# A change to a kernel

A Trainium2 kernel in Tile. Each change is traced through the code before it is run; then its result is given, and at the end why.

## The inputs

From the reference program:

~~~python
kernel_name = 'mk_conv_preact_d2_conv_nhwc128_59e05d'
~~~

The reference program's inputs, by name, type and shape:

~~~text
x: float32 [1, 256, 256, 128]
L0_conv_kv_x: float32 [1, 256, 256, 128]
L0_conv_mask_bias: float32 [1, 256, 1, 1, 256]
L0_conv_triangle_bias: float32 [1, 1, 4, 256, 256]
L0_conv_wq: float32 [4, 32, 128]
L0_conv_wk: float32 [4, 32, 128]
L0_conv_wv: float32 [4, 32, 128]
L0_conv_wg: float32 [4, 32, 128]
L0_conv_bg: float32 [4, 32]
L0_conv_wo: float32 [128, 128]
L0_conv_bo: float32 [128]
L1_conv_in_proj_w: float32 [512, 128]
L1_conv_conv_w: float32 [256, 1, 3, 3]
L1_conv_conv_b: float32 [256]
L1_conv_x_proj_w: float32 [4, 40, 256]
L1_conv_dt_proj_w: float32 [4, 256, 8]
L1_conv_dt_proj_b: float32 [4, 256]
L1_conv_A_logs: float32 [1024, 16]
L1_conv_Ds: float32 [1024]
L1_conv_norm_g: float32 [256]
L1_conv_norm_b: float32 [256]
L1_conv_out_proj_w: float32 [128, 256]
~~~

## The kernel

This version passes the check below. Parts that the changes do not touch are left out, as marked.

~~~python
from contextlib import ExitStack
import concourse.bass as bass
import concourse.tile as tile
from concourse import mybir
from concourse.masks import make_identity
from concourse._compat import with_exitstack
F32 = mybir.dt.float32
AF = mybir.ActivationFunctionType
ALU = mybir.AluOpType
AX = mybir.AxisListType
PSUM = bass.MemoryType.PSUM
DRAM = bass.MemoryType.DRAM
P = 128
N = 256
C = 128
NB = N // P
H, CH = 4, 32
RG = 4
EPS = 1e-5
D = 256
ND = D // P
ST = 16
R = 8
K = 4
LR = 4
T = LR * N
NCHK = N // LR
QT = T // 512
TB = T // P
GS = 8
def _group_norm_scale(nc, pool, psum, stats, gmat, eps, tag):
    mv = pool.tile([P, 2], F32, tag="gn_mv", name=f"mv_{tag}")
    nc.vector.bn_aggr(mv, stats)
    ps = psum.tile([P, 512], F32, tag="m", name=f"gps_{tag}")
    nc.tensor.matmul(ps[:, 0:1], gmat, mv[:, 0:1], start=True, stop=True)
# ... lines 36 to 38 left out
    nc.vector.tensor_sub(dlt[:, 0:1], mv[:, 0:1], mr[:, 0:1])
    nc.vector.tensor_mul(dlt[:, 0:1], dlt[:, 0:1], dlt[:, 0:1])
    nc.vector.tensor_add(dlt[:, 0:1], dlt[:, 0:1], mv[:, 1:2])
    ps2 = psum.tile([P, 512], F32, tag="m", name=f"gps2_{tag}")
    nc.tensor.matmul(ps2[:, 0:1], gmat, dlt[:, 0:1], start=True, stop=True)
    nc.vector.tensor_scalar(dlt[:, 1:2], ps2[:, 0:1], eps, None, ALU.add)
# ... lines 45 to 47 left out
def _normalise(nc, out, in_, mr):
    nc.vector.tensor_scalar(out, in_, mr[:, 0:1], mr[:, 1:2], ALU.subtract, ALU.mult)
def _layer0(tc, ctx, const, ident, gmat, vec, a, x1):
# ... lines 51 to 53 left out
    NG = N // RG
    BPG = RG * NB
    keep = ctx.enter_context(tc.tile_pool(name="l0keep", bufs=1))
    ld = ctx.enter_context(tc.tile_pool(name="l0ld", bufs=3))
    wk = ctx.enter_context(tc.tile_pool(name="l0wk", bufs=2))
    hp = ctx.enter_context(tc.tile_pool(name="l0head", bufs=5))
    ps_s = ctx.enter_context(tc.tile_pool(name="l0ps_s", bufs=3, space=PSUM))
    ps_m = ctx.enter_context(tc.tile_pool(name="l0ps_m", bufs=5, space=PSUM))
    def tokens(src, g):
        return src[g * RG : (g + 1) * RG].rearrange("r (b p) c -> p (r b) c", p=P)
    wT = {}
    for w in ("wq", "wk", "wv", "wg", "wo"):
        raw = ld.tile([P, C], F32, tag="wraw", name=f"raw_{w}")
        src = a[f"L0_conv_{w}"]
        nc.sync.dma_start(raw, src if w == "wo" else src.rearrange("h d c -> (h d) c"))
        pt = ps_m.tile([P, 512], F32, tag="m", name=f"pt_{w}")
        nc.tensor.transpose(pt[:, 0:P], raw, ident)
        wT[w] = keep.tile([P, P], F32, tag=w, name=f"{w}T")
        nc.scalar.copy(wT[w], pt[:, 0:P])
# ... lines 73 to 77 left out
    tri = keep.tile([P, NB, H, N], F32, tag="tri", name="tri")
    for b in range(NB):
# ... lines 80 to 83 left out
    st0 = keep.tile([P, N * N // 512, 6], F32, tag="st0", name="st0")
    for g in range(NG):
        xt = ld.tile([P, BPG, C], F32, tag="xt", name=f"xs_{g}")
        nc.sync.dma_start(xt, tokens(x, g))
        for j in range(BPG // 4):
            pt = ps_m.tile([P, 512], F32, tag="m", name=f"xsp_{g}_{j}")
            for i in range(4):
                nc.tensor.transpose(pt[:, i * P : (i + 1) * P], xt[:, 4 * j + i, :], ident)
            nc.vector.bn_stats(st0[:, g * (BPG // 4) + j, :], pt)
    mr0 = _group_norm_scale(nc, const, ps_m, st0.rearrange("p s f -> p (s f)"), gmat, EPS, "x")
    st1 = keep.tile([P, N * N // 512, 6], F32, tag="st1", name="st1")
    scale = 1.0 / float(CH) ** 0.5
    def project(g, st):
        xt = ld.tile([P, BPG, C], F32, tag="xt", name=f"xt_{g}")
        nc.sync.dma_start(xt, tokens(x, g))
        kt = ld.tile([P, BPG, C], F32, tag="kt", name=f"kt_{g}")
        nc.sync.dma_start(kt, tokens(kv, g))
        mk = ld.tile([P, RG, N], F32, tag="mk", name=f"mk_{g}")
        msrc = a["L0_conv_mask_bias"][0, g * RG : (g + 1) * RG, 0, 0, :]
        nc.sync.dma_start(mk, msrc.partition_broadcast(P))
        yield
        xn = wk.tile([P, RG * N], F32, tag="xn", name=f"xn_{g}")
        kvT = wk.tile([P, RG * N], F32, tag="kvT", name=f"kvT_{g}")
        for j in range(BPG // 4):
            cols = slice(j * 512, (j + 1) * 512)
            pt = []
            for src in (xt, kt):
                pt.append(ps_m.tile([P, 512], F32, tag="m", name=f"tp_{g}_{j}"))
                for i in range(4):
                    nc.tensor.transpose(pt[-1][:, i * P : (i + 1) * P], src[:, 4 * j + i, :], ident)
            yield
            _normalise(nc, xn[:, cols], pt[0], mr0)
            nc.scalar.copy(kvT[:, cols], pt[1])
        qT = wk.tile([P, RG * N], F32, tag="qT", name=f"qT_{g}")
        kT = wk.tile([P, RG * N], F32, tag="kT", name=f"kT_{g}")
        gT = wk.tile([P, RG * N], F32, tag="gT", name=f"gT_{g}")
        v = wk.tile([P, BPG, C], F32, tag="v", name=f"v_{g}")
        for j in range(BPG // 4):
            cols = slice(j * 512, (j + 1) * 512)
            pq = ps_m.tile([P, 512], F32, tag="m", name=f"pq_{g}_{j}")
            nc.tensor.matmul(pq, wT["wq"], xn[:, cols], start=True, stop=True)
            pk = ps_m.tile([P, 512], F32, tag="m", name=f"pk_{g}_{j}")
            nc.tensor.matmul(pk, wT["wk"], kvT[:, cols], start=True, stop=True)
            yield
            nc.vector.tensor_scalar(qT[:, cols], pq, scale, None, ALU.mult)
            nc.scalar.copy(kT[:, cols], pk)
        pend = []
        for j in range(BPG // 4):
            pv = ps_m.tile([P, 512], F32, tag="m", name=f"pv_{g}_{j}")
# ... lines 133 to 138 left out
            pend.append(pv)
        yield
        for j, pv in enumerate(pend):
            nc.scalar.copy(v[:, 4 * j : 4 * j + 4, :].rearrange("p t e -> p (t e)"), pv)
        pend = []
        for j in range(BPG // 4):
            pg = ps_m.tile([P, 512], F32, tag="m", name=f"pg_{g}_{j}")
            nc.tensor.matmul(pg, wT["wg"], xn[:, j * 512 : (j + 1) * 512], start=True, stop=True)
            pend.append(pg)
        yield
        for j, pg in enumerate(pend):
            nc.scalar.activation(gT[:, j * 512 : (j + 1) * 512], pg, AF.Sigmoid, bias=vec["bg"])
        x1t = wk.tile([P, BPG, C], F32, tag="x1t", name=f"x1t_{g}")
        st.update(xt=xt, mk=mk, qT=qT, kT=kT, gT=gT, v=v, x1t=x1t)
    def scores(g, r, h, st, row):
        if h == 0:
            row["rs"] = hp.tile([P, NB, H], F32, tag="rs", name=f"rs_{g}_{r}")
            bias = wk.tile([P, NB * H, N], F32, tag="bias", name=f"bias_{g}_{r}")
            nc.gpsimd.tensor_tensor(
                bias, tri.rearrange("p b h k -> p (b h) k"),
                st["mk"][:, r : r + 1, :].to_broadcast([P, NB * H, N]), ALU.add,
            )
            row["bias"] = bias.rearrange("p (b h) k -> p b h k", h=H)
        hs = slice(h * CH, (h + 1) * CH)
        s_ps = ps_s.tile([P, NB, N], F32, tag="s", name=f"s_{g}_{r}_{h}")
        for b in range(NB):
            nc.tensor.matmul(
                s_ps[:, b, :],
                st["qT"][hs, r * N + b * P : r * N + (b + 1) * P],
                st["kT"][hs, r * N : (r + 1) * N],
                start=True, stop=True,
            )
        s = hp.tile([P, NB, N], F32, tag="s", name=f"ss_{g}_{r}_{h}")
        nc.vector.tensor_tensor(s, s_ps, row["bias"][:, :, h, :], ALU.add)
        nm = hp.tile([P, NB], F32, tag="nm", name=f"nm_{g}_{r}_{h}")
        nc.vector.tensor_reduce(nm, s, AX.X, ALU.max, negate=True)
        for b in range(NB):
            nc.scalar.activation(
                s[:, b, :], s[:, b, :], AF.Exp, bias=nm[:, b : b + 1],
# ... lines 178 to 180 left out
    def turn(g, r, h, row):
        s = row.pop(h)
        pT = ps_s.tile([P, NB, N], F32, tag="s", name=f"pT_{g}_{r}_{h}")
        for kb in range(NB):
            for b in range(NB):
                nc.tensor.transpose(
                    pT[:, kb, b * P : (b + 1) * P], s[:, b, kb * P : (kb + 1) * P], ident
                )
        e = hp.tile([P, NB, N], F32, tag="e", name=f"e_{g}_{r}_{h}")
        if h % 2 == 0:
            nc.vector.tensor_copy(e, pT)
        else:
            nc.scalar.copy(e, pT)
        row[("e", h)] = e
    def product(g, r, h, st, row):
        if h == 0:
            row["po"] = ps_m.tile([P, NB, C], F32, tag="m", name=f"po_{g}_{r}")
        e, po = row.pop(("e", h)), row["po"]
        hs = slice(h * CH, (h + 1) * CH)
        for b in range(NB):
            for kb in range(NB):
                nc.tensor.matmul(
                    po[:, b, hs],
                    e[:, kb, b * P : (b + 1) * P],
                    st["v"][:, r * NB + kb, hs],
                    start=kb == 0, stop=kb == NB - 1,
                )
    def end_row(g, r, st, row):
        xt, gT, x1t, rs, po = st["xt"], st["gT"], st["x1t"], row["rs"], row["po"]
        nc.vector.reciprocal(rs, rs)
        o = hp.tile([P, NB, C], F32, tag="o", name=f"o_{g}_{r}")
        nc.vector.tensor_tensor(
            o.rearrange("p b (h d) -> p (b h) d", h=H),
            po.rearrange("p b (h d) -> p (b h) d", h=H),
            rs.rearrange("p b h -> p (b h)").unsqueeze(2).to_broadcast([P, NB * H, CH]),
            ALU.mult,
        )
        yield
        pot = ps_m.tile([P, N], F32, tag="m", name=f"pot_{g}_{r}")
        for b in range(NB):
            nc.tensor.transpose(pot[:, b * P : (b + 1) * P], o[:, b, :], ident)
        yield
        og = hp.tile([P, N], F32, tag="og", name=f"og_{g}_{r}")
        nc.vector.tensor_tensor(og, pot, gT[:, r * N : (r + 1) * N], ALU.mult)
        yield
        pout = ps_m.tile([P, NB, C], F32, tag="m", name=f"pout_{g}_{r}")
        for b in range(NB):
            nc.tensor.matmul(pout[:, b, :], og[:, b * P : (b + 1) * P], wT["wo"], start=True, stop=False)
            nc.tensor.matmul(pout[:, b, :], ones, bo, start=False, stop=True)
        yield
        nc.vector.tensor_tensor(
            x1t[:, r * NB : (r + 1) * NB, :], pout, xt[:, r * NB : (r + 1) * NB, :], ALU.add
        )
        if r < RG - 1:
            return
        nc.gpsimd.dma_start(tokens(x1, g), x1t)
        yield
        for j in range(BPG // 4):
            pt = ps_m.tile([P, 512], F32, tag="m", name=f"x1p_{g}_{j}")
            for i in range(4):
                nc.tensor.transpose(pt[:, i * P : (i + 1) * P], x1t[:, 4 * j + i, :], ident)
            yield
            nc.vector.bn_stats(st1[:, g * (BPG // 4) + j, :], pt)
    units = [(g, r, h) for g in range(NG) for r in range(RG) for h in range(H)]
    AHEAD = 3
    groups = [{} for _ in range(NG)]
    rows = {}
    running = {}
    def drain(gen):
        for _ in gen:
            pass
    running["project"] = project(0, groups[0])
    tails = []
    for i in range(len(units) + AHEAD):
        if i < len(units):
            g, r, h = units[i]
            if r == 0 and h == 0:
                drain(running["project"])
                running["project"] = project(g + 1, groups[g + 1]) if g + 1 < NG else iter(())
            if h == 0:
                rows[g, r] = {}
            scores(g, r, h, groups[g], rows[g, r])
        if i >= AHEAD - 1 and i - AHEAD + 1 < len(units):
            g, r, h = units[i - AHEAD + 1]
            turn(g, r, h, rows[g, r])
        if i >= AHEAD:
            g, r, h = units[i - AHEAD]
            product(g, r, h, groups[g], rows[g, r])
            if h == H - 1:
                for t in tails:
                    drain(t)
                tails = [end_row(g, r, groups[g], rows.pop((g, r)))]
        for t in (*tails, running["project"]):
            next(t, None)
    for t in tails:
        drain(t)
    return _group_norm_scale(nc, const, ps_m, st1.rearrange("p s f -> p (s f)"), gmat, EPS, "x1")
# ... lines 278 to 283 stand in the diff
    wz = const.tile([P, ND, P], F32, tag="wz", name="wz")
    xpw = const.tile([P, K, ND, R + 2 * ST], F32, tag="xpw", name="xpw")
    dtw = const.tile([R, K, ND, P], F32, tag="dtw", name="dtw")
    dD = const.tile([P, ND, P], F32, tag="dD", name="dD")
    woT = const.tile([P, ND, C], F32, tag="woT", name="woT")
    negA = const.tile([P, K * ND, ST], F32, tag="negA", name="negA")
    eps = const.tile([P, 1], F32, tag="eps", name="eps")
    nc.vector.memset(eps, EPS)
    nmr = const.tile([P, 1], F32, tag="nmr", name="nmr")
    nc.vector.tensor_scalar(nmr, mr[:, 0:1], mr[:, 1:2], -1.0, ALU.mult, ALU.mult)
    with tc.tile_pool(name="l1w", bufs=2) as wp, tc.tile_pool(name="l1wps", bufs=4, space=PSUM) as wps:
        def transposed(dst, src, rows):
            pt = wps.tile([P, 512], F32, tag="w", name="wt_ps")
            nc.tensor.transpose(pt[0 : src.shape[1], 0:rows], src, ident[0:rows, 0:rows])
            nc.scalar.copy(dst, pt[0 : src.shape[1], 0:rows])
        win = wp.tile([P, 2 * ND, C], F32, tag="win", name="win")
        nc.sync.dma_start(win, a["L1_conv_in_proj_w"].rearrange("(j p) c -> p j c", p=P))
        cw = wp.tile([P, ND, 9], F32, tag="cw", name="cw")
        nc.sync.dma_start(cw, a["L1_conv_conv_w"].rearrange("(j p) o u v -> p j (o u v)", p=P))
        for j in range(ND):
            for t in range(9):
                wt = wp.tile([P, C], F32, tag="wt", name=f"wt_{j}_{t}")
                nc.vector.tensor_scalar(wt, win[:, j, :], cw[:, j, t : t + 1], None, ALU.mult)
                transposed(wtap[:, j, t, :], wt, P)
            transposed(wz[:, j, :], win[:, ND + j, :], P)
        xraw = wp.tile([R + 2 * ST, K, D], F32, tag="xraw", name="xraw")
        nc.sync.dma_start(xraw, a["L1_conv_x_proj_w"].rearrange("k r d -> r k d"))
        draw = wp.tile([P, K * ND, R], F32, tag="draw", name="draw")
        nc.sync.dma_start(draw, a["L1_conv_dt_proj_w"].rearrange("k (j p) r -> p (k j) r", p=P))
        oraw = wp.tile([C, D], F32, tag="oraw", name="oraw")
        nc.sync.dma_start(oraw, a["L1_conv_out_proj_w"])
        for j in range(ND):
            transposed(woT[:, j, :], oraw[:, j * P : (j + 1) * P], C)
            for k in range(K):
                transposed(xpw[:, k, j, :], xraw[:, k, j * P : (j + 1) * P], R + 2 * ST)
                transposed(dtw[:, k, j, :], draw[:, k * ND + j, :], P)
        araw = wp.tile([P, K * ND, ST], F32, tag="araw", name="araw")
        nc.sync.dma_start(araw, a["L1_conv_A_logs"].rearrange("(j p) s -> p j s", p=P))
        nc.scalar.activation(araw, araw, AF.Exp)
        nc.vector.tensor_scalar(negA, araw, -1.0, None, ALU.mult)
        dsum = wp.tile([P, ND], F32, tag="dsum", name="dsum")
        nc.vector.tensor_reduce(
            dsum, vec["D"].rearrange("p (k j) -> p j k", j=ND), AX.X, ALU.add
        )
        for j in range(ND):
            nc.vector.tensor_scalar(dD[:, j, :], ident, dsum[:, j : j + 1], None, ALU.mult)
# ... lines 330 to 337 stand in the diff
    ps_m = ctx.enter_context(tc.tile_pool(name="l1ps_m", bufs=2, space=PSUM))
    def bank(name):
        return ps_m.tile([P, 512], F32, tag="m", name=name)
    def view(t, order):
        return t if order == 0 else t.rearrange("h w c -> w h c")
    def tok(t, order, r0, r1):
        return view(t, order)[r0:r1].rearrange("r (b p) c -> p r b c", p=P)
    def load_tokens(dst, src, order, r0, r1):
        for b in range(NB):
            nc.sync.dma_start(dst[:, 0 : r1 - r0, b, :], tok(src, order, r0, r1)[:, :, b, :])
    work = [(k, k % 2, c) for k in (0, 2, 1, 3) for c in range(NCHK)]
    hst = [const.tile([P, ND, ST], F32, tag=f"hst{k}", name=f"hst{k}") for k in range(K)]
    for k in range(K):
        nc.vector.memset(hst[k], 0.0)
    xn = const.tile([P, LR + 2, N + 2], F32, tag="xn", name="xn")
    nc.gpsimd.memset(xn, 0.0)
    live = {}
# ... lines 355 to 366 stand in the diff
            xt = p1.tile([P, LR + 1, NB, C], F32, tag="xt", name=f"xt1_{i}")
            load_tokens(xt, x1, o, r0, r1)
            if c == 0:
                nc.gpsimd.memset(xn[:, 0, :], 0.0)
            else:
# ... lines 372 to 379 stand in the diff
                pend = []
                for j, nr in two:
                    pt = bank(f"xtp_{i}_{j}")
                    for q in range(nr):
                        for b in range(NB):
                            nc.tensor.transpose(
                                pt[:, q * N + b * P : q * N + (b + 1) * P], xt[:, j + q, b, :],
# ... lines 387 to 400 stand in the diff
                    pc = bank(f"cv_{i}_{j}_{q}")
# ... lines 402 to 432 stand in the diff
            for j in range(ND):
                nc.tensor.matmul(
                    pq[0 : R + 2 * ST, :], xpw[:, k, j, :], xc[:, j, q * 512 : (q + 1) * 512],
# ... lines 436 to 450 stand in the diff
                pd = bank(f"dp_{i}_{j}_{q}")
                nc.tensor.matmul(
# ... lines 453 to 501 stand in the diff
            for u in range(4):
                nc.tensor.transpose(
# ... lines 504 to 516 stand in the diff
                for u in range(4):
                    nc.tensor.transpose(
# ... lines 519 to 673 stand in the diff
    const = ctx.enter_context(tc.tile_pool(name="const", bufs=1))
    dram = ctx.enter_context(tc.tile_pool(name="dram", bufs=1, space=DRAM))
    x1 = dram.tile([N, N, C], F32, tag="x1", name="x1_d")
    ident = const.tile([P, P], F32, tag="ident", name="ident")
    make_identity(nc, ident)
    gmat = const.tile([P, P], F32, tag="gmat", name="gmat")
    nc.gpsimd.memset(gmat, 0.25)
    g3 = gmat.rearrange("p (g s) -> p g s", s=4)
    nc.gpsimd.affine_select(
        out=g3, in_=g3, compare_op=ALU.is_ge, fill=0.0, base=0,
        pattern=[[-4, P // 4], [0, 4]], channel_multiplier=1,
    )
    nc.gpsimd.affine_select(
        out=g3, in_=g3, compare_op=ALU.is_ge, fill=0.0, base=3,
        pattern=[[4, P // 4], [0, 4]], channel_multiplier=-1,
    )
    rows = [
        ("bg", a["L0_conv_bg"].rearrange("h d -> (h d)").unsqueeze(0)),
        ("dt_b", a["L1_conv_dt_proj_b"].rearrange("k (j p) -> (k j) p", p=P)),
        ("D", a["L1_conv_Ds"].rearrange("(j p) -> j p", p=P)),
        ("norm_g", a["L1_conv_norm_g"].rearrange("(j p) -> j p", p=P)),
        ("norm_b", a["L1_conv_norm_b"].rearrange("(j p) -> j p", p=P)),
        ("conv_b", a["L1_conv_conv_b"].rearrange("(j p) -> j p", p=P)),
    ]
    n_rows = sum(src.shape[0] for _, src in rows)
    vecs = const.tile([P, n_rows], F32, tag="vecs", name="vecs")
    vec = {}
    with tc.tile_pool(name="vraw", bufs=1) as vp, tc.tile_pool(name="vps", bufs=1, space=PSUM) as vps:
        raw = vp.tile([n_rows, P], F32, tag="raw", name="vraw")
        at = 0
        for name, src in rows:
            n = src.shape[0]
            nc.sync.dma_start(raw[at : at + n, :], src)
            vec[name] = vecs[:, at : at + n]
            at += n
        pt = vps.tile([P, 512], F32, tag="v", name="vt_ps")
        nc.tensor.transpose(pt[:, 0:n_rows], raw, ident[0:n_rows, 0:n_rows])
        nc.scalar.copy(vecs, pt[:, 0:n_rows])
    with ExitStack() as l0:
        mr1 = _layer0(tc, l0, const, ident, gmat, vec, a, x1)
    _layer1(tc, ctx, const, dram, ident, vec, mr1, a, x1, out[0])
_INS = [
    "x", "L0_conv_kv_x", "L0_conv_mask_bias", "L0_conv_triangle_bias", "L0_conv_wq", "L0_conv_wk",
    "L0_conv_wv", "L0_conv_wg", "L0_conv_bg", "L0_conv_wo", "L0_conv_bo", "L1_conv_in_proj_w",
    "L1_conv_conv_w", "L1_conv_conv_b", "L1_conv_x_proj_w", "L1_conv_dt_proj_w",
    "L1_conv_dt_proj_b", "L1_conv_A_logs", "L1_conv_Ds", "L1_conv_norm_g", "L1_conv_norm_b",
    "L1_conv_out_proj_w",
]
def kernel(**inputs):
# ... lines 723 to 729 left out
    for name in _INS:
        v = _np.ascontiguousarray(inputs[name])
        arrays[f"in_{name}_dram"] = v
        args[name] = nc.dram_tensor(
            f"in_{name}_dram", v.shape, _mybir.dt.from_np(v.dtype), kind="ExternalInput"
        ).ap()
    out = nc.dram_tensor("out_0_dram", (1, N, N, C), F32, kind="ExternalOutput").ap()
# ... lines 737 to 740 left out
~~~

## The check

Each version is built for the chip and then run in the instruction-level simulator with its race detector on. The run must end, and the outputs must be finite and agree with the reference within bounds. A version can fail by a data race, a semaphore race, a deadlock, NaN or inf, wrong values, a read of memory that it has not written, or a refusal by the build. The simulator fills memory that was never written with NaN and refuses most reads of bytes that still belong to an earlier tile. Tile gives a tile its slot at its first write; tiles of one tag take their slots in the order in which the code first writes them, while other ready work may be reordered; a deadlock over slots is found when the kernel is built.

## Change 1, to the kernel above

~~~diff
--- before.py
+++ after.py
@@ -278,6 +278,7 @@
 def _layer1(tc, ctx, const, dram, ident, vec, mr, a, x1, out):
     nc = tc.nc
     xc_d = [dram.tile([NCHK, P, ND, T], F32, tag=f"xc{o}", name=f"xc_d{o}") for o in range(2)]
+    xcT_d = dram.tile([N, N, D], F32, tag="xcT", name="xcT_d")
     yrow_d = dram.tile([N, N, D], F32, tag="yrow", name="yrow_d")
     ycol_d = dram.tile([N, N, D], F32, tag="ycol", name="ycol_d")
     wtap = const.tile([P, ND, 9, P], F32, tag="wtap", name="wtap")
@@ -330,8 +331,8 @@
     p1 = ctx.enter_context(tc.tile_pool(name="l1p1", bufs=1))
     p2 = ctx.enter_context(tc.tile_pool(name="l1p2", bufs=2))
     p3 = ctx.enter_context(tc.tile_pool(name="l1p3", bufs=3))
-    p4 = ctx.enter_context(tc.tile_pool(name="l1p4", bufs=4))
     ring = ctx.enter_context(tc.tile_pool(name="l1ring", bufs=GS))
+    scaled = ctx.enter_context(tc.tile_pool(name="l1sc", bufs=5))
     bcd = ctx.enter_context(tc.tile_pool(name="l1bcd", bufs=3, space=DRAM))
     ps_s = ctx.enter_context(tc.tile_pool(name="l1ps_s", bufs=2, space=PSUM))
     ps_y = ctx.enter_context(tc.tile_pool(name="l1ps_y", bufs=1, space=PSUM))
@@ -355,12 +356,23 @@
     def chunk(i):
         k, o, c = work[i]
         return k, o, (c if k < 2 else NCHK - 1 - c)
+    SU = ND * ST
+    total = SU * len(work)
+    def token_rows(dst, r0):
+        return dst[r0 : r0 + LR].rearrange("r (b p) d -> p (r b) d", p=P)
     def prep(i):
         k, o, cc = chunk(i)
-        fwd = k < 2
-        w = {}
+        w = {"ready": False}
         live[i] = w
-        if fwd:
+        def new_xc():
+            w["xc"] = p1.tile([P, ND, T], F32, tag="xc", name=f"xc_{i}")
+            return w["xc"]
+        def turned(dst, src, name):
+            pt = bank(name)
+            for u in range(4):
+                nc.tensor.transpose(pt[:, u * P : (u + 1) * P], src(u), ident)
+            return lambda: nc.scalar.copy(dst, pt.rearrange("p (u c) -> p u c", c=P) if len(dst.shape) == 3 else pt)
+        if k == 0:
             c = cc
             r0 = 0 if c == 0 else c * LR + 1
             r1 = N if c == NCHK - 1 else (c + 1) * LR + 1
@@ -372,8 +384,7 @@
                 nc.gpsimd.tensor_copy(xn[:, 0:2, :], xn[:, LR : LR + 2, :])
             if c == NCHK - 1:
                 nc.gpsimd.memset(xn[:, LR + 1, :], 0.0)
-            yield
-            yield
+            yield (-8, False)
             base = r0 - (c * LR - 1)
             groups = [(j, min(2, r1 - r0 - j)) for j in range(0, r1 - r0, 2)]
             for two in (groups[0:2], groups[2:]):
@@ -387,14 +398,13 @@
                                 ident,
                             )
                     pend.append((base + j, nr, pt))
-                yield
+                yield (-7, False)
                 for r, nr, pt in pend:
                     nc.scalar.activation(
                         xn[:, r : r + nr, 1 : N + 1],
                         pt[:, 0 : nr * N].rearrange("p (r n) -> p r n", n=N),
                         AF.Identity, bias=nmr, scale=mr[:, 1:2],
                     )
-            xc = None
             for j in range(ND):
                 pend = []
                 for q in range(QT):
@@ -402,31 +412,46 @@
                     for t in range(9):
                         u, v = divmod(t, 3)
                         nc.tensor.matmul(
-                            pc,
-                            wtap[:, j, t if o == 0 else 3 * v + u, :],
-                            xn[:, 2 * q + u : 2 * q + u + 2, v : v + N],
+                            pc, wtap[:, j, t, :], xn[:, 2 * q + u : 2 * q + u + 2, v : v + N],
                             start=t == 0, stop=t == 8,
                         )
-                        if t % 3 == 2:
-                            yield
+                        if t % 3 == 2 and (q, t) != (QT - 1, 8):
+                            yield (-6, False)
                     pend.append((q, pc))
-                if xc is None:
-                    xc = p1.tile([P, ND, T], F32, tag="xc", name=f"xc_{i}")
+                yield (0, True)
+                xc = w["xc"] if j else new_xc()
                 for q, pc in pend:
                     nc.scalar.activation(
                         xc[:, j, q * 512 : (q + 1) * 512], pc, AF.Silu,
                         bias=vec["conv_b"][:, j : j + 1],
                     )
-            yield
             nc.sync.dma_start(xc_d[o][cc], xc)
+            yield (10, False)
+        elif k == 1:
+            yield (0, False)
+            xc = new_xc()
+            for hh in range(2):
+                xs = p1.tile([P, 2, NB, D], F32, tag="xt", name=f"xs_{i}_{hh}")
+                load_tokens(xs, xcT_d, 1, cc * LR + 2 * hh, cc * LR + 2 * hh + 2)
+                yield (3 + 4 * hh, False)
+                pend = [
+                    turned(
+                        xc[:, j, hh * 512 : (hh + 1) * 512],
+                        lambda u: xs[:, u // NB, u % NB, j * P : (j + 1) * P],
+                        f"xsp_{i}_{hh}_{j}",
+                    )
+                    for j in range(ND)
+                ]
+                yield (4 + 4 * hh, False)
+                for f in pend:
+                    f()
+            nc.sync.dma_start(xc_d[o][cc], xc)
+            yield (10, False)
         else:
-            for _ in range(10):
-                yield
-            xc = p1.tile([P, ND, T], F32, tag="xc", name=f"xc_{i}")
+            yield (11 if k == 2 else 6, False)
+            xc = new_xc()
             nc.sync.dma_start(xc, xc_d[o][cc])
-            for _ in range(7):
-                yield
-        w["xc"] = xc
+            yield (14, False)
         px = []
         for q in range(QT):
             pq = bank(f"xp_{i}_{q}")
@@ -436,15 +461,14 @@
                     start=j == 0, stop=j == ND - 1,
                 )
             px.append(pq)
-        yield
+        yield (11, False)
         xd = p1.tile([R + 2 * ST, T], F32, tag="xd", name=f"xd_{i}")
         for q in range(QT):
             nc.scalar.copy(xd[:, q * 512 : (q + 1) * 512], px[q][0 : R + 2 * ST, :])
         bc = bcd.tile([2 * ST, T], F32, tag="bc", name=f"bc_{i}")
         nc.sync.dma_start(bc, xd[R : R + 2 * ST, :])
-        w["bc"] = bc.rearrange("(two n) t -> n two t", two=2)
-        dt = p2.tile([P, ND, T], F32, tag="dt", name=f"dt_{i}")
-        w["dt"] = dt
+        w["b"], w["c"] = bc[0:ST], bc[ST : 2 * ST]
+        w["dt"], w["dtu"] = [None] * ND, [None] * ND
         for j in range(ND):
             pend = []
             for q in range(QT):
@@ -453,49 +477,77 @@
                     pd, dtw[:, k, j, :], xd[0:R, q * 512 : (q + 1) * 512], start=True, stop=True
                 )
                 pend.append((q, pd))
-            yield
+            yield (12 if j == 0 else 21, True)
+            pool = p2 if j == 0 else p1
+            dt = pool.tile([P, T], F32, tag=f"dt{j}", name=f"dt_{i}_{j}")
+            w["dt"][j] = dt
+            b = vec["dt_b"][:, k * ND + j : k * ND + j + 1]
             for q, pd in pend:
                 cols = slice(q * 512, (q + 1) * 512)
-                b = vec["dt_b"][:, k * ND + j : k * ND + j + 1]
-                nc.scalar.activation(dt[:, j, cols], pd, AF.Softplus, bias=b)
-        yield
-        dtu = p2.tile([P, ND, T], F32, tag="dtu", name=f"dtu_{i}")
-        nc.gpsimd.tensor_tensor(dtu, dt, xc, ALU.mult)
-        w["dtu"] = dtu
-    def load_bc(i, n):
-        t = ring.tile([P, 2, T], F32, tag="bc", name=f"b_{i}_{n}")
-        nc.sync.dma_start(t, live[i]["bc"][n].partition_broadcast(P))
-        live[i]["b", n] = t
+                nc.scalar.activation(dt[:, cols], pd, AF.Softplus, bias=b)
+            yield (0, False)
+            dtu = pool.tile([P, T], F32, tag=f"dtu{j}", name=f"dtu_{i}_{j}")
+            w["dtu"][j] = dtu
+            nc.gpsimd.tensor_tensor(dtu, dt, xc[:, j, :], ALU.mult)
+            if j == 0:
+                yield (18, False)
+                pt = bank(f"btp_{i}")
+                for t in range(TB):
+                    nc.tensor.transpose(
+                        pt[:, t * (R + ST) : (t + 1) * (R + ST)],
+                        xd[0 : R + ST, t * P : (t + 1) * P], ident[0 : R + ST, 0 : R + ST],
+                    )
+                assert all(t[1] >= i for t in queue)
+                w["bT"] = p1.tile([P, TB, R + ST], F32, tag="bT", name=f"bT_{i}")
+                nc.scalar.copy(
+                    w["bT"].rearrange("p t n -> p (t n)"), pt[:, 0 : TB * (R + ST)]
+                )
+                w["dtuT"] = p1.tile([P, TB, D], F32, tag="dtuT", name=f"dtuT_{i}")
+            yield (19 if j == 0 else 23, False)
+            pend = [
+                turned(
+                    w["dtuT"][:, 4 * q : 4 * q + 4, j * P : (j + 1) * P],
+                    lambda u: dtu[:, (4 * q + u) * P : (4 * q + u + 1) * P],
+                    f"dtp_{i}_{j}_{q}",
+                )
+                for q in range(QT)
+            ]
+            if j == 0:
+                for f in pend:
+                    f()
+            else:
+                yield (24, False)
+                for f in pend:
+                    f()
+                w["ready"] = True
+        if k == 2:
+            for hh in range(2):
+                xs = p1.tile([P, 2 * NB, D], F32, tag="xt", name=f"xs_{i}_{hh}")
+                pend = [
+                    turned(
+                        xs[:, :, j * P : (j + 1) * P],
+                        lambda u: xc[:, j, (4 * hh + u) * P : (4 * hh + u + 1) * P],
+                        f"xsp_{i}_{hh}_{j}",
+                    )
+                    for j in range(ND)
+                ]
+                yield (25, False)
+                for f in pend:
+                    f()
+                r0 = cc * LR + 2 * hh
+                nc.sync.dma_start(
+                    xcT_d[r0 : r0 + 2].rearrange("r (b p) d -> p (r b) d", p=P), xs
+                )
     def finish(i):
         k, o, cc = chunk(i)
-        ys = live[i]["ys"]
         r0 = cc * LR
         if k != 3:
-            dst = yrow_d if k != 1 else ycol_d
-            nc.sync.dma_start(
-                dst[r0 : r0 + LR].rearrange("r (b p) d -> p (r b) d", p=P), ys
-            )
-            yield
+            yield (3, False)
+            nc.sync.dma_start(token_rows(yrow_d if k != 1 else ycol_d, r0), live[i]["ys"])
             return
         xt = p1.tile([P, LR + 1, NB, C], F32, tag="xt", name=f"xt3_{i}")
         load_tokens(xt, x1, 1, r0, r0 + LR)
-        yield
-        bs = p1.tile([P, TB, 6], F32, tag="bs", name=f"bs_{i}")
-        mv = p1.tile([P, TB, 2], F32, tag="mv", name=f"mv_{i}")
-        for t in range(TB):
-            nc.vector.bn_stats(bs[:, t, :], ys[:, t, :])
-            nc.vector.bn_aggr(mv[:, t, :], bs[:, t, :])
-            if t % 2 == 1:
-                yield
-        rstd = p1.tile([P, TB, 1], F32, tag="rstd", name=f"rstd_{i}")
-        nc.scalar.activation(rstd, mv[:, :, 1:2], AF.Ln, bias=eps)
-        nc.scalar.activation(rstd, rstd, AF.Exp, scale=-0.5)
-        yield
-        for t in range(TB):
-            nc.gpsimd.tensor_scalar(
-                ys[:, t, :], ys[:, t, :], mv[:, t, 0:1], rstd[:, t, :], ALU.subtract, ALU.mult
-            )
-        xf = xn.rearrange("p r n -> p (r n)")
+        yield (2, False)
         pend = []
         for g in range(2):
             pt = bank(f"x3p_{i}_{g}")
@@ -504,13 +556,45 @@
                     pt[:, u * P : (u + 1) * P], xt[:, 2 * g + u // NB, u % NB, :], ident
                 )
             pend.append(pt)
-        yield
+        yield (3, False)
+        xf = xn.rearrange("p r n -> p (r n)")
         for g, pt in enumerate(pend):
             nc.scalar.activation(
                 xf[:, g * 512 : (g + 1) * 512], pt, AF.Identity, bias=nmr, scale=mr[:, 1:2]
             )
-        yg = p1.tile([P, ND, T], F32, tag="yg", name=f"yg_{i}")
-        for j in range(ND):
+        ys = live[i]["ys"]
+        bs = p1.tile([P, TB, 6], F32, tag="bs", name=f"bs_{i}")
+        mv = p1.tile([P, TB, 2], F32, tag="mv", name=f"mv_{i}")
+        for t in range(TB):
+            nc.vector.bn_stats(bs[:, t, :], ys[:, t, :])
+            nc.vector.bn_aggr(mv[:, t, :], bs[:, t, :])
+            if t == TB // 2 - 1:
+                yield (4, False)
+        yield (5, True)
+        rstd = p1.tile([P, TB, 1], F32, tag="rstd", name=f"rstd_{i}")
+        nc.scalar.activation(rstd, mv[:, :, 1:2], AF.Ln, bias=eps)
+        nc.scalar.activation(rstd, rstd, AF.Exp, scale=-0.5)
+        yield (6, False)
+        mrs = p1.tile([P, TB, 1], F32, tag="mrs", name=f"mrs_{i}")
+        nc.vector.scalar_tensor_tensor(mrs, mv[:, :, 0:1], -1.0, rstd, ALU.mult, ALU.mult)
+        def gate(j):
+            pend = []
+            for q in range(QT):
+                pz = bank(f"z_{i}_{j}_{q}")
+                nc.tensor.matmul(
+                    pz, wz[:, j, :], xf[:, q * 512 : (q + 1) * 512], start=True, stop=True
+                )
+                pend.append((q, pz))
+            return pend
+        def opened(pend):
+            sz = p1.tile([P, T], F32, tag="sz", name=f"sz_{i}")
+            for q, pz in pend:
+                nc.scalar.activation(sz[:, q * 512 : (q + 1) * 512], pz, AF.Silu)
+            return sz
+        yg = wtap.rearrange("p j t c -> p (j t c)")[:, 0 : ND * T].rearrange(
+            "p (j t) -> p j t", j=ND
+        )
+        def normed(j):
             pend = []
             for q in range(QT):
                 pt = bank(f"yt_{i}_{j}_{q}")
@@ -519,155 +603,277 @@
                         pt[:, u * P : (u + 1) * P], ys[:, 4 * q + u, j * P : (j + 1) * P], ident
                     )
                 pend.append((q, pt))
-            yield
+            return pend
+        def scaled_shifted(j, pend):
             for q, pt in pend:
                 nc.scalar.activation(
                     yg[:, j, q * 512 : (q + 1) * 512], pt, AF.Identity,
                     bias=vec["norm_b"][:, j : j + 1], scale=vec["norm_g"][:, j : j + 1],
                 )
-        sz = p1.tile([P, ND, T], F32, tag="sz", name=f"sz_{i}")
-        for j in range(ND):
-            pend = []
-            for q in range(QT):
-                pz = bank(f"z_{i}_{j}_{q}")
-                nc.tensor.matmul(
-                    pz, wz[:, j, :], xf[:, q * 512 : (q + 1) * 512], start=True, stop=True
-                )
-                pend.append((q, pz))
-            yield
-            for q, pz in pend:
-                nc.scalar.activation(sz[:, j, q * 512 : (q + 1) * 512], pz, AF.Silu)
-        yield
-        nc.gpsimd.tensor_tensor(sz, sz, yg, ALU.mult)
-        yield
-        yield
+        z = gate(0)
+        yield (7, False)
+        for t in range(TB):
+            nc.scalar.activation(
+                ys[:, t, :], ys[:, t, :], AF.Identity, bias=mrs[:, t, :], scale=rstd[:, t, :]
+            )
+            if t == TB // 2 - 1:
+                yield (8, False)
+        yield (9, True)
+        sz = opened(z)
+        yg0 = normed(0)
+        yield (10, False)
+        scaled_shifted(0, yg0)
+        yield (11, False)
+        nc.gpsimd.tensor_tensor(yg[:, 0, :], yg[:, 0, :], sz, ALU.mult)
+        z = gate(1)
+        yield (12, True)
+        sz = opened(z)
+        yg1 = normed(1)
+        yield (14, False)
+        scaled_shifted(1, yg1)
+        yield (15, False)
+        nc.gpsimd.tensor_tensor(yg[:, 1, :], yg[:, 1, :], sz, ALU.mult)
+        yield (18, False)
+        pend = []
         for g in range(2):
             po = bank(f"out_{i}_{g}")
             for u in range(4):
                 t = 4 * g + u
                 for j in range(ND):
                     nc.tensor.matmul(
-                        po[:, u * P : (u + 1) * P], sz[:, j, t * P : (t + 1) * P], woT[:, j, :],
+                        po[:, u * P : (u + 1) * P], yg[:, j, t * P : (t + 1) * P], woT[:, j, :],
                         start=j == 0, stop=j == ND - 1,
                     )
-            yield
+            pend.append(po)
+        yield (20, False)
+        for g, po in enumerate(pend):
             rows = xt[:, 2 * g : 2 * g + 2, :, :].rearrange("p r b c -> p (r b c)")
             nc.vector.tensor_tensor(rows, rows, po, ALU.add)
-        yield
+        yield (22, False)
         for b in range(NB):
             nc.sync.dma_start(tok(out, 1, r0, r0 + LR)[:, :, b, :], xt[:, 0:LR, b, :])
     passes = ((0, 0), (0, 1), (1, 1), (1, 0))
-    steps = [(p, g, j, g * GS + m, m) for p, (g, j) in enumerate(passes) for m in range(GS)]
-    units = [(i, *s) for i in range(len(work)) for s in steps]
-    slot, inp = {}, {}
+    def at(u):
+        i, s = divmod(u, SU)
+        p, m = divmod(s, GS)
+        g, j = passes[p]
+        return i, p, g, j, g * GS + m, m
+    slot, decays, inp, states, prod, bt, ct, sc = {}, {}, {}, {}, {}, {}, {}, {}
+    bring = p3
+    def load_b(u):
+        i, p, g, j, n, m = at(u)
+        bt[u] = bring.tile([P, T], F32, tag="b", name=f"b_{u}")
+        nc.sync.dma_start(bt[u], live[i]["b"][n].partition_broadcast(P))
+    def load_c(i, n):
+        ct[i, n] = ring.tile([P, T], F32, tag="c", name=f"c_{i}_{n}")
+        nc.sync.dma_start(ct[i, n], live[i]["c"][n].partition_broadcast(P))
+    def new_slot(u):
+        slot[u] = ps_s.tile([P, T], F32, tag="s", name=f"s_{u}")
+        return slot[u]
     def decay(u):
-        i, p, g, j, n, m = units[u]
-        k = work[i][0]
-        slot[u] = ps_s.tile([P, T], F32, tag="s", name=f"dA_{i}_{n}_{j}")
+        i, p, g, j, n, m = at(u)
+        if u % 4 < 2:
+            decays[u] = new_slot(u)
+        else:
+            decays[u] = p2.tile([P, T], F32, tag="dA", name=f"dA_{u}")
         nc.scalar.activation(
-            slot[u], live[i]["dt"][:, j, :], AF.Exp, scale=negA[:, k * ND + j, n : n + 1]
+            decays[u], live[i]["dt"][j], AF.Exp,
+            scale=negA[:, work[i][0] * ND + j, n : n + 1],
         )
     def feed(u):
-        i, p, g, j, n, m = units[u]
-        inp[u] = p4.tile([P, T], F32, tag="bu", name=f"bu_{i}_{n}_{j}")
-        nc.gpsimd.tensor_tensor(
-            inp[u], live[i]["dtu"][:, j, :], live[i]["b", n][:, 0, :], ALU.mult
+        i, p, g, j, n, m = at(u)
+        inp[u] = p2.tile([P, T], F32, tag="bu", name=f"bu_{u}")
+        nc.gpsimd.tensor_tensor(inp[u], live[i]["dtu"][j], bt.pop(u), ALU.mult)
+    def scale_block(i, n, t):
+        assert live[i]["ready"], (i, n, [(d.base, d.on, d.gen.gi_frame.f_lineno) for d in sides])
+        if t == 0:
+            sc[i, n] = scaled.tile([P, TB, D], F32, tag="sc", name=f"sc_{i}_{n}")
+        nc.scalar.mul(
+            sc[i, n][:, t, :], live[i]["dtuT"][:, t, :], live[i]["bT"][:, t, R + n : R + n + 1]
         )
-    def add_tokens(y, src, j, start):
+    def feed_turned(u):
+        i, p, g, j, n, m = at(u)
+        assert not any(t[1:3] == (i, n) for t in queue)
+        inp[u] = new_slot(u)
+        for t in range(TB):
+            nc.tensor.transpose(
+                inp[u][:, t * P : (t + 1) * P], sc[i, n][:, t, j * P : (j + 1) * P], ident
+            )
+    def add_tokens(y, src, start):
         for q in range(QT):
             nc.tensor.matmul(
-                y[:, 4 * q : 4 * q + 4, :], ident, src[:, 4 * q : 4 * q + 4, j * P : (j + 1) * P],
+                y[:, 4 * q : 4 * q + 4, :], ident, src[:, 4 * q : 4 * q + 4, :],
                 start=start, stop=False,
             )
-    def unit(u, late, sides):
-        i, p, g, j, n, m = units[u]
+    def load_sum(i, j):
         k, o, cc = chunk(i)
-        fwd = k < 2
+        r0 = cc * LR
+        live[i]["yl"] = p1.tile([P, TB, P], F32, tag="yl", name=f"yl_{i}_{j}")
+        yl = live[i]["yl"].rearrange("p (r b) d -> p r b d", b=NB)
+        src = (ycol_d if k == 3 else yrow_d)[:, :, j * P : (j + 1) * P]
+        load_tokens(yl, src, 1 if k == 1 else 0, r0, r0 + LR)
+    late = []
+    def add_up(u):
+        i, p, g, j, n, m = at(u)
+        k = work[i][0]
         w = live[i]
-        if u + 1 < len(units):
-            decay(u + 1)
-        if u + 3 < len(units):
-            feed(u + 3)
-        while late:
-            late.pop()()
-        for s in sides:
-            next(s, None)
-        if m == 0 and p != 2:
-            w["y"] = ps_y.tile([P, TB, P], F32, tag="y", name=f"y_{i}_{p}")
-            if p == 3:
-                add_tokens(w["y"], w["part"], 0, True)
-            elif k == 0:
-                for t in range(TB):
-                    nc.tensor.matmul(
-                        w["y"][:, t, :], w["xc"][:, j, t * P : (t + 1) * P], dD[:, j, :],
-                        start=t % 4 == 0, stop=False,
-                    )
-        y = w["y"]
-        if m == 0 and p >= 2 and k != 0:
-            add_tokens(y, w["yl"], j, False)
-        first = m == 0 and p < 2 and k != 0
+        first = False
+        if m == 0:
+            if p != 2:
+                w["y"] = ps_y.tile([P, TB, P], F32, tag="y", name=f"y_{i}_{p}")
+                if p == 3:
+                    add_tokens(w["y"], w["part"], True)
+                elif k == 2:
+                    for t in range(TB):
+                        nc.tensor.matmul(
+                            w["y"][:, t, :], w["xc"][:, j, t * P : (t + 1) * P], dD[:, j, :],
+                            start=t % 4 == 0, stop=False,
+                        )
+                else:
+                    first = True
+            if p >= 2 and k != 0:
+                add_tokens(w["y"], w["yl"], False)
         last = m == GS - 1 and p != 1
-        a, b = slot.pop(u), inp.pop(u)
-        onpool = m % 4 == 1
-        h = b if onpool else a
-        eng = nc.gpsimd if onpool else nc.vector
-        rev = (lambda x: x) if fwd else (lambda x: x[:, ::-1])
-        nc.vector.tensor_tensor_scan(
-            rev(h), rev(a), rev(b), hst[k][:, j, n : n + 1], ALU.mult, ALU.add
-        )
-        end = T - 1 if fwd else 0
-        hc = p3.tile([P, T], F32, tag="hc", name=f"hc_{i}_{n}_{j}")
-        eng.tensor_tensor(hc, h, w["b", n][:, 1, :], ALU.mult)
-        nc.scalar.copy(hst[k][:, j, n : n + 1], h[:, end : end + 1])
+        hc = prod.pop(u)
         for t in range(TB):
             nc.tensor.matmul(
-                y[:, t, :], hc[:, t * P : (t + 1) * P], ident, is_transpose=True,
+                w["y"][:, t, :], hc[:, t * P : (t + 1) * P], ident, is_transpose=True,
                 start=first and t % 4 == 0, stop=last and t % 4 == 3,
             )
-        if p == 1:
-            load_bc(i, GS + m)
-        if p == 3 and i + 1 < len(work):
-            load_bc(i + 1, m)
-        if p == 0 and m == GS - 1 and k != 0:
-            w["yl"] = p1.tile([P, TB, D], F32, tag="yl", name=f"yl_{i}")
-            r0 = cc * LR
-            yl = w["yl"].rearrange("p (r b) d -> p r b d", b=NB)
-            if k == 1:
-                load_tokens(yl, yrow_d, 1, r0, r0 + LR)
-            else:
-                load_tokens(yl, yrow_d if k == 2 else ycol_d, 0, r0, r0 + LR)
         if last:
             def leave():
                 if p == 0:
                     w["part"] = p1.tile([P, TB, P], F32, tag="part", name=f"part_{i}")
-                    nc.scalar.copy(w["part"], y)
+                    nc.scalar.copy(w["part"], w["y"])
                     return
                 if p == 2:
                     w["ys"] = p1.tile([P, TB, D], F32, tag="ys", name=f"ys_{i}")
-                nc.scalar.copy(w["ys"][:, :, j * P : (j + 1) * P], y)
+                nc.scalar.copy(w["ys"][:, :, j * P : (j + 1) * P], w["y"])
             late.append(leave)
-    def drain(s):
-        for _ in s:
+    def scan(u):
+        i, p, g, j, n, m = at(u)
+        k = work[i][0]
+        rev = (lambda x: x) if k < 2 else (lambda x: x[:, ::-1])
+        a, b = decays.pop(u), inp.pop(u)
+        nc.vector.tensor_tensor_scan(
+            rev(b), rev(a), rev(b), hst[k][:, j, n : n + 1], ALU.mult, ALU.add
+        )
+        states[u] = b
+    def times_c(u):
+        i, p, g, j, n, m = at(u)
+        prod[u] = p3.tile([P, T], F32, tag="hc", name=f"hc_{u}")
+        eng = nc.gpsimd if u % 4 < 2 else nc.vector
+        eng.tensor_tensor(prod[u], states[u], ct[i, n], ALU.mult)
+    def carry(u):
+        i, p, g, j, n, m = at(u)
+        k = work[i][0]
+        end = T - 1 if k < 2 else 0
+        nc.scalar.copy(hst[k][:, j, n : n + 1], states.pop(u)[:, end : end + 1])
+    queue = []
+    def plan(i):
+        for g in range(2):
+            for b, m in enumerate((2, 3, 6, 7)):
+                if g == 0:
+                    s = SU * (i - 1) + (25, 26, 27, 30)[b]
+                else:
+                    s = SU * i + (0, 10, 11, 14)[b]
+                for t in range(TB):
+                    queue.append((s, i, g * GS + m, t))
+    RATE = (2, 4, 3, 4)
+    sides = []
+    turn = next(i for i, t in enumerate(work) if t[0] == 1)
+    class Side:
+        def __init__(self, gen, base):
+            self.gen, self.base, self.on = gen, base, (-99, False)
+    def run_sides(u):
+        taken = False
+        for d in list(sides):
+            s, table = d.on
+            if u - d.base < s or (table and (u % 4 != 1 or taken)):
+                continue
+            taken = taken or table
+            d.on = next(d.gen, None)
+            if d.on is None:
+                sides.remove(d)
+        return taken
+    def run_scaling(u, most):
+        while queue and most and queue[0][0] <= u:
+            scale_block(*queue.pop(0)[1:])
+            most -= 1
+    def step(u):
+        i, s = divmod(u, SU)
+        q = u % 4
+        ok = lambda v: 0 <= v < total
+        if ok(u - 1):
+            carry(u - 1)
+        if ok(u + 1) and q in (3, 0):
+            decay(u + 1)
+        if ok(u + 3) and q in (3, 0):
+            decay(u + 3)
+        if ok(u + 3) and q in (1, 2):
+            feed(u + 3)
+        if ok(u + 1) and q in (1, 2):
+            feed_turned(u + 1)
+        if q == 2:
+            while late:
+                late.pop(0)()
+        if s == 0:
+            if ok(u):
+                plan(i + 1) if i + 1 < len(work) else None
+            if 0 < i <= len(work):
+                sides.append(Side(finish(i - 1), SU * i))
+            if i + 1 < len(work) and work[i + 1][0] != 0 and i + 1 != turn:
+                sides.append(Side(prep(i + 1), SU * i))
+        if s == SU - 10 and i + 2 < len(work) and work[i + 2][0] == 0:
+            sides.append(Side(prep(i + 2), SU * (i + 1)))
+        if s == 21 and i + 1 == turn:
+            whole(prep(turn))
+        taken = run_sides(u)
+        if ok(u):
+            run_scaling(u, 1 if taken else RATE[s // GS])
+        for v in {0: (u - 3, u - 2), 1: (u - 2,), 2: (u - 2,), 3: ()}[q]:
+            if ok(v):
+                add_up(v)
+        if ok(u):
+            scan(u)
+            times_c(u)
+        if ok(u + 8) and q < 2:
+            load_b(u + 8)
+        if ok(u - 3):
+            vi, p, g, j, n, m = at(u - 3)
+            if p == 1:
+                load_c(vi, GS + m)
+            elif p == 3 and vi + 1 < len(work):
+                load_c(vi + 1, m)
+        if ok(u) and work[i][0] != 0:
+            if s == 9:
+                load_sum(i, 1)
+            elif s == 20:
+                load_sum(i, 0)
+    def whole(gen):
+        for _ in gen:
             pass
     with tc.manual_schedule():
-        drain(prep(0))
+        whole(prep(0))
+        plan(0)
+        for u in (0, 1, 4):
+            load_b(u)
         for m in range(GS):
-            load_bc(0, m)
+            load_c(0, m)
+        sides.append(Side(prep(1), 0))
+        for u in range(-10, 0):
+            run_sides(u)
+        run_scaling(0, 3 * TB)
         decay(0)
-        for u in range(3):
-            feed(u)
-        late = []
-        for i in range(len(work)):
-            done = finish(i - 1) if i > 0 else iter(())
-            ahead = prep(i + 1) if i + 1 < len(work) else iter(())
-            for s in range(len(steps)):
-                if s == len(steps) - GS:
-                    drain(ahead)
-                unit(i * len(steps) + s, late, [done, ahead])
-            drain(done)
-            live.pop(i - 2, None)
-        late.pop()()
-        drain(finish(len(work) - 1))
+        decay(2)
+        feed(0)
+        feed(1)
+        load_b(5)
+        for u in range(total + SU):
+            step(u)
+            if u >= total + 4 and not sides:
+                break
+        assert not (sides or queue or late or prod or states)
 @with_exitstack
 def kernel_body(ctx: ExitStack, tc: tile.TileContext, a, out):
     nc = tc.nc
~~~

### Trace

1. Hunks in order:
 - New DRAM tile `xcT_d`. Pool `p4` goes and `scaled` (bufs=5) comes.
 - `prep` yields `(step, table)`. Conv runs only for `k == 0`, `k == 1` re-reads `xcT_d`, and `k == 2` writes it.
 - `dt`/`dtu` split per `j` (p2 for 0, p1 for 1). New p1 tags `bT` and `dtuT`.
 - `finish` is re-phased, `yg` becomes a view of `wtap`, and `mrs` is new.
 - The unit loop becomes `step(u)`: `ps_s` "s", p2 "dA"/"bu", p3 "b"/"hc", ring "c", `queue`, `sides`.

2. SBUF, bytes per partition, 32-byte rounding.
 - const: ident and gmat 1024, vecs (23 columns) 96, group-norm about 128 (part of those lines is left out), wtap 9216, wz 1024, xpw 1280, dtw 4096, dD 1024, woT 1024, negA 512, eps and nmr 64, hst 512, xn 6208. Sum 26208.
 - p1: xt 5120, xc 8192, xd 4096, dt1 4096, dtu1 4096, bT 768, dtuT 8192, bs/mv/rstd/mrs 320, sz 4096, yl 4096, part 4096, ys 8192. Sum 55360.
 - p2: dt0, dtu0, dA, bu, two each, 32768. p3: 24576. ring: 32768. scaled: 5 × 8192 = 40960.
 - Total 212640 against about 208 KiB, nearer 212,800. It fits by about 200 bytes; the unseen group-norm tags are the main uncertainty.
 - PSUM: ps_s 4 banks, ps_y 2, ps_m 2, so 8.

3. `ps_s` slots (two). The first writes go in unit order. At u=3, `decay(4)` takes unit 2's slot; `times_c(2)` ran at step 2 and `carry(2)` opens step 3. At u=4, `decay(5)` follows `carry(3)`. At u=1, `feed_turned(2)` follows `scan(0)`, the last reader of that decay. The last trip repeats this modulo 4.

4. `hc`, three buffers. `times_c(3)` reuses hc 0, read by `add_up(0)` at u=2. `times_c(4)` reuses hc 1, read at u=4 before it. `times_c(5)` reuses hc 2, also read at u=4. The lists `{0: (u - 3, u - 2), 1: (u - 2,), 2: (u - 2,), 3: ()}` cover each unit once.

5. "b", three buffers: loads 0, 1, 4, then feeds 0 and 1, then load 5. Step 0 loads 8 into the slot of 1, already fed. Step 1 feeds 4, then loads 9. "bu" with two buffers: `feed(4)` at u=1 follows `carry(0)` at u=1. "c": `load_c(i, 8)` at u=11 follows `times_c(8)`, the last use of c 0; its first use is at 16.

6. `sc`, five buffers. n=2,3,6,7,10 fill them. n=11 starts at 10, after `feed_turned(10)` at u=9 frees n=2. n=14 starts at 12, after step 10. n=15 starts at 14, after step 13. For the next chunk, n=3, 6, 7 start at 27, 29, 31, after steps 25, 26, 29. Deadlines: 32 group-0 blocks from 25 at rate 4 leave four for the next s=0..2, and unit 7 is turned at step 6. The 24 blocks from s=10 run 4,4,4,1,4,4 and then 3, ending at 16, before the `assert all(t[1] >= i for t in queue)` at 18 or 19. No assertion fires.

7. `ready`. A slow `prep` (k=3) runs 0, 6, 14, 15, then `(12, True)` at 17, then 18, 19, 20, 21, 22, 23, 24. `ready` is set at 24 and scaling for i+1 starts at 25. dt1 is overwritten at 21; the last `j=1` decays (21 and 23) are issued at step 20. dtu1 is overwritten at 22; its last feed is at 18.

8. `xc`, one buffer. `k == 2` reads it for dD in `add_up(0)` and `add_up(8)`, steps 2 and 10; the next `new_xc` waits for 11. Other k do not read it later. For the turn, i=127 runs `whole(prep(128))` at s=21, when every earlier `prep` has written its `xcT_d` rows; the DMA dependencies go through that tile.

9. `xcT_d` layout: block `4 * hh + u` is row u // 2, half u % 2, matching `"r (b p) d -> p (r b) d"`. Order 1 reads it with h and w swapped, so the conv values are the same. The lambdas run inside `turned`, so no late binding of `j`.

10. Operands. In `scan`, units 0 and 1 have the decay in PSUM and bu in SBUF; units 2 and 3 have dA in SBUF and the input in PSUM. That is one PSUM input each, where the Trainium skill's PSUM page says a second would read as zeros. GpSimd multiplies only units 0 and 1, whose state is in SBUF, so its ban on PSUM is kept. `bT` column `R + n` is B because xd rows are dt, B, C.

11. `y` and `late`: unit 7's `add_up` is at u=9, `late` at 10 copies `part`, then `add_up(8)` takes a new `y`. yl for j=1 loads at 9 and is read at 18; j=0 loads at 20 and is read at 26. Flags: `first` when nothing precedes, else `start=False`. ys of the last pass is copied at s=2; `finish` reads it at 3.

12. `ps_m`, two banks with two sides. In k=0, `prep(i+1)` frees its banks at 24, ahead of `prep(i+2)` in the list. In k=3, `finish` takes `out_*` at 18 and reads them at 20, while `prep` asks for `btp` at 19. Is that a cycle? The transposes wait for the Vector adds of step 20. On Vector only `scan(19)` and `times_c(19)` precede them; `feed_turned(19)` was at 18, its dA at 16, and hc 16 was read at 18. Nothing before the adds needs Tensor work after `btp`, so Tensor waits and then proceeds. How the builder treats this under `manual_schedule` is not shown; other ready work may run.

13. `yg` inside `wtap`: 2048 of 2304 elements, and the conv's last read belongs to k=0. `xf` in xn likewise. sz's second write at 13 follows the multiply at 11. The end loop runs to `total + 22`, so `sides` empties before the assertion.

14. Weighing: no unwritten read, no stale value and no missing order was found. The riskiest new access is `btp` at step 19 while both `out_*` banks are held; `nc.vector.tensor_tensor(rows, rows, po, ALU.add)` closes it, since it depends on nothing later on Tensor. The margin of about 200 bytes is second. A pass is forecast, with a build-time slot deadlock as the main alternative.

Verdict before the run: it passes the check (chance of passing: 70 in 100).

### Result

The version passed the check. It also gave the right result on a Trainium2 chip.

## Why change 1 passed

A near version deadlocked:

~~~text
DeadlockException: Deadlock detected!
Tile xc_128_145357 (needed by I-145440, InstTensorCopy from kernel.py::374) is waiting for a slot of tag 'xc' of pool 'l1p1' (bufs=1); all of that tag's slots are held by xc_127_144730.
Tile bu_4072_145469 (needed by I-145470, InstTensorTensor from kernel.py::685) is waiting for a slot of tag 'bu' of pool 'l1p2' (bufs=2); all of that tag's slots are held by bu_4068_145346, bu_4069_145377.
Tile b_4077_145466 (needed by I-145467, InstDMACopy from kernel.py::665) is waiting for a slot of tag 'b' of pool 'l1p3' (bufs=3); all of that tag's slots are held by b_4072_145311, b_4073_145341, b_4076_145433.
[cut]
~~~

From that version to this one (the hunks that bear on the fault; 13 others are left out):

~~~diff
--- before.py
+++ after.py
@@ -777,6 +780,7 @@
                 for t in range(TB):
                     queue.append((s, i, g * GS + m, t))
-    RATE = (2, 3, 2, 4)
+    RATE = (2, 4, 3, 4)
     sides = []
+    turn = next(i for i, t in enumerate(work) if t[0] == 1)
     class Side:
         def __init__(self, gen, base):
@@ -832,8 +823,10 @@
             if 0 < i <= len(work):
                 sides.append(Side(finish(i - 1), SU * i))
-            if i + 1 < len(work) and work[i + 1][0] != 0:
+            if i + 1 < len(work) and work[i + 1][0] != 0 and i + 1 != turn:
                 sides.append(Side(prep(i + 1), SU * i))
         if s == SU - 10 and i + 2 < len(work) and work[i + 2][0] == 0:
             sides.append(Side(prep(i + 2), SU * (i + 1)))
+        if s == 21 and i + 1 == turn:
+            whole(prep(turn))
         taken = run_sides(u)
         if ok(u):
~~~

The easiest place to break was the change from k=2 to k=1, chunk 127 to chunk 128. `xc` has one buffer (`p1`, bufs=1). Chunk 127 still reads its `xc` inside the unit loop: `add_up` multiplies `w["xc"]` by `dD` when k == 2, for unit 0 at step 2 and unit 8 at step 10.

The near version started `prep(128)` as a side at step 0 of chunk 127. With the yields printed here (0, 3, 4), its first copy into `xc_128` falls at step 4. The message says that copy waits for the slot held by `xc_127`. The releasing `dD` matmuls of unit 8 write a new `y`, whose one buffer (`l1ps_y`, bufs=1) is freed by the Scalar copy into `part` that `late` issues at step 10. In the order of the printed code that copy stands behind the blocked one on Scalar, so the wait closes on itself. The message names no such chain. `bu_4072` (unit 8 of chunk 127, its slots held by 4068 and 4069) and `b_4077` are likely consequences: `carry(4068)` also runs on Scalar.

This version excludes that side with `i + 1 != turn` and calls `whole(prep(turn))` at s == 21, after step 10 and after the last j=1 decays (step 20) and feeds (step 18) that read `dt1` and `dtu1`.

The deciding rule, that a slot is granted only after its holder's last reader and that a circular wait is found at build, comes from the message and the given build rule. The k=2 chunks keep it with `yield (11 if k == 2 else 6, False)`.

The trace in hindsight. Step 8 carried the deciding fact: the last read of `xc` is at step 10 and `new_xc` comes at 11, or at 21 for the turn. It explained 21 by the `xcT_d` rows, though `prep(127)` had issued those by step 26 of chunk 126; the single `xc` slot, which the near version hit, was not tied to 21. Step 14 ranked `btp` as the riskiest access instead.

The result settles two doubts. The total of step 2, which rested partly on the left-out group-norm lines, was accepted. The `btp` wait of step 12, where the builder's handling was a guess, formed no cycle.

To carry over. When prefetch for the next chunk moves into the current chunk's steps, compare each one-buffer tile's first write with the last step that still reads the old tile, separately at each change of pass; then check whether that reader depends on work queued behind the write.
